# A change to a kernel

A Trainium2 kernel in raw Bass for eight cores. Each change is traced through the code before it is run; then its result is given, and at the end why.

## The kernel

This version passes the check below. Parts that the changes do not touch are left out, as marked.

~~~python
from contextlib import ExitStack
import numpy as np
import concourse.bass as bass
from concourse import mybir
F32 = mybir.dt.float32
F32R = mybir.dt.float32r
BF16 = mybir.dt.bfloat16
I32 = mybir.dt.int32
ALU = mybir.AluOpType
ACT = mybir.ActivationFunctionType
X = mybir.AxisListType.X
NB, L, C = 1, 1024, 128
NCORES, NSEQ = 8, 4
P = 128
T = L // P
H0, E0 = 16, 8
GH = 4
HH = 2 * GH
# ... lines 19 to 21 left out
QB = 16
WIN_SCALE = float(np.float32(1) / np.sqrt(np.float32(E0)))
L1_SCALE = float(E1) ** -0.5
NEG = -1e30
LN_EPS = 1e-5
C_ID, C_KLE, C_JGT, C_BLK, C_CAUS, C_SELA, C_SELB, C_HM, C_HMS, C_H4, C_PICK = (
    0, 128, 256, 384, 512, 768, 896, 1024, 1032, 1040, 1044)
C_N = 1046
W_QKVA, W_QKVS, W_PA, W_OS, W_O, W_1, W_2, W_FC, W_PROJ = 0, 384, 768, 896, 1024, 1152, 1664, 2176, 2688
W_N = 3200
V_G1, V_B1, V_BQA, V_BKA, V_BQS, V_BKS, V_BPA, V_BOS, V_GM, V_BM, V_B1M, V_LNW, V_LNB = (
    0, 1, 2, 3, 4, 5, 6, 7, 8, 9, 10, 14, 18)
V_N = 22
# ... lines 35 to 43 stand in the diff
    + [(f"w1_{f}", "a", (0, 1, 3, 2)[f]) for f in range(FB)] + [("mlp", "v", 0)]
# ... lines 45 to 52 left out
    def __init__(self, sem, per_seq, before=0):
        self.sem, self.per_seq, self.before = sem, per_seq, before
    def __call__(self, b, count):
        return self.sem, b * self.per_seq + (self.before + count)
TQ = T // 2
# ... lines 58 to 63 left out
NPAIR = H1 // 2
# ... lines 65 to 72 left out
def ring_order():
    uses = [("k", 0, 0), ("k", 0, 1), ("q", 0)]
    for i in range(NPAIR + 2):
        p, r, more = i - 1, i - 2, i + 1 < NPAIR
        pair = 0 <= p < NPAIR
# ... lines 78 to 86 left out
        uses += [("t", p, 0, 1)] if pair else []
        uses += [("v", m) for m in range(4, V_AHEAD)] if i == 0 else []
        uses += [("t", p, 4, 1), ("t", p, 4, 0), ("t", p, 3, 1)] if pair else []
# ... lines 90 to 95 stand in the diff
T_ORDER = ((0, 1, 2, 4, 3), (1, 2, 0, 4, 3))
HALF = TQ // 2 * FI
WN = 2 * 3 * P + FI
FP4_STEPS = 18
def program(nc, x, head_w, wv_t, wo_t, wtab, vtab, rtab, ctab, w_gate, w_up, w_down, out):
    with ExitStack() as ctx:
        def sb(name, shape, dt=F32):
            return ctx.enter_context(nc.sbuf_tensor(name, shape, dt))
        def sem(name):
            return ctx.enter_context(nc.semaphore(name))
        def sig(name, per_seq, before=0):
            return Signal(sem(name), per_seq, before)
        cst = sb("cst", [P, C_N])
        vec = sb("vec", [P, V_N])
        row = sb("row", [P, R_N])
        ident = cst[:, C_ID:C_ID + P]
        hmask = cst[:, C_HM:C_HM + HH]
        hmask_s = cst[:, C_HMS:C_HMS + HH]
        gmask = cst[:, C_H4:C_H4 + GH]
        ident_b = sb("ident_b", [P, P], BF16)
        causal_b = sb("causal_b", [P, 2 * P], BF16)
# ... lines 117 to 123 stand in the diff
        bsum = sb("bsum", [P, 1])
# ... lines 125 to 131 left out
        tmp = sb("tmp", [P, T, C])
        st = sb("st", [P, 8, T])
        hst = sb("hst", [P, 5, T])
        xnT = sb("xnT", [P, L])
        xaT = sb("xaT", [P, L])
        wdT = xaT[:, TQ * P:TQ * P + 3 * P].rearrange("p (k n) -> p k n", k=3)
        sumT = sb("sumT", [P, L])
# ... lines 139 to 141 left out
        xc = sumT[:, :].rearrange("p (t c) -> p t c", t=T)
# ... lines 143 to 159 stand in the diff
        nm1 = sb("nm1", [P, 2, 2, TQ])
# ... lines 161 to 166 left out
        with ExitStack() as layer0:
            def sb0(name, shape, dt=F32):
                return layer0.enter_context(nc.sbuf_tensor(name, shape, dt))
# ... lines 170 to 190 stand in the diff
            kT_hi, kT_lo = ([sb1(f"kT_{part}{k}", [P, L], F32R) for k in range(2)] for part in ("hi", "lo"))
            qT_hi, qT_lo = ([sb1(f"qT_{part}{k}", [P, TQ * P], F32R) for k in range(2)] for part in ("hi", "lo"))
# ... lines 193 to 213 left out
        pair = [ctx.enter_context(nc.psum_tensor(f"pair{i}", [P, 2, 512], F32)) for i in range(4)]
# ... lines 215 to 218 left out
        def jflat(name):
            return flat(JOBS[JOB[name]][2])
        def jtiles(name):
            return tiles(JOBS[JOB[name]][2])
        def bank(n):
            return pair[n // 2][:, n % 2, :]
        vec_in = sem("vec_in")
        cst_in = sem("cst_in")
        qkv_in = sem("qkv_in")
        row_in = sem("row_in")
        wts_in = sem("wts_in")
        wstage_in = sem("ffn_weights_in")
        tern_ready = sem("ternary_ready")
# ... lines 232 to 234 left out
        hw_in = sem("hw_in")
        stored = sig("stored", 16)
        pool_const = sem("pool_const")
        filled = sig("filled", len(JOBS))
        by_v = sig("drained_by_vector", sum(e == "v" for _, e, _ in JOBS))
        by_a = sig("drained_by_scalar", sum(e == "a" for _, e, _ in JOBS))
        v_own = sem("v_own")
        stat_in = sig("stat_in", 5)
        rstd_out = sig("rstd_out", 5)
# ... lines 244 to 264 stand in the diff
        lin_pv = sig("lin_pv", 32)
        lin_out = sig("lin_out", T)
        fc_full = sig("fc_filled", T)
# ... lines 268 to 306 left out
        set_pe = sem("setup_pe")
        set_v = sem("setup_v")
        set_a = sem("setup_a")
        ready = sem("result_ready")
        block = ctx.enter_context(nc.Block())
# ... lines 312 to 317 stand in the diff
        def ring_bank(*use):
            return bank(RING_BANKS[RING_AT[use] % 3])
# ... lines 320 to 340 left out
        def v_ready(eng, p):
            tiles_done = (p // 4 + 1) * T
            eng.wait_ge(v_by_a, tiles_done // 2)
            eng.wait_ge(v_by_v, tiles_done // 2)
        @block.sync
        def _(sp):
            sp.dma_start(xs[:, :, :], x.rearrange("(t p) c -> p t c", p=P)).then_inc(x_in.sem, 16)
            sp.dma_start(wts[:, W_PA:W_N], wtab[:, W_PA:W_N]).then_inc(wts_in, 16)
# ... lines 349 to 358 stand in the diff
                sp.dma_start(wnat[:, k, 0:2, :], w[0:2 * P, :].rearrange("(t p) c -> p t c", p=P)).then_inc(wstage_in, 16)
                sp.dma_start(wnat[0:FI - 2 * P, k, 2, :], w[2 * P:FI, :]).then_inc(wstage_in, 16)
            sp.dma_start(xn[:, 6:8, :].rearrange("p t c -> p (t c)"), w_down[:, 0:2 * P]).then_inc(wstage_in, 16)
            sp.dma_start(wdn_rest[:, :], w_down[:, 2 * P:FI]).then_inc(wstage_in, 16)
            sp.wait_ge(ready, 1)
            sp.dma_start(out.rearrange("(t p) c -> p t c", p=P), xdq).then_inc(stored.sem, 16)
            sp.wait_ge(*stored(0, 16))
        @block.gpsimd
        def _(pool):
# ... lines 368 to 382 stand in the diff
                pool.tensor_scalar(above, m, half[:, k:k + 1], None, ALU.is_gt).then_inc(tern_own, 1)
                pool.tensor_scalar(below, m, half[:, 2 + k:3 + k], None, ALU.is_lt).then_inc(tern_own, 1)
# ... lines 385 to 401 stand in the diff
                    if n == 0:
                        pool.wait_ge(*feat(b, 2))
                    if n >= 3:
                        pool.wait_ge(*lin_a(b, 4 * (n - 2)))
# ... lines 406 to 419 stand in the diff
                pick = [cst[:, C_PICK + k:C_PICK + k + 1] for k in range(2)]
# ... lines 421 to 476 left out
        def _(act):
            act.dma_start(vec[:, :], vtab).then_inc(vec_in, 16)
            act.dma_start(cst[:, :], ctab).then_inc(cst_in, 16)
            act.dma_start(wts[:, 0:W_PA], wtab[:, 0:W_PA]).then_inc(qkv_in, 16)
            act.dma_start(row[:, :], rtab.partition_broadcast(P)).then_inc(row_in, 16)
            act.wait_ge(cst_in, 16)
            act.wait_ge(vec_in, 16)
# ... lines 484 to 493 stand in the diff
                full("xaT")
                act.activation(xaT[:, :], jflat("xaT"), ACT.Identity, bias=vec[:, V_B1:V_B1 + 1],
                               scale=vec[:, V_G1:V_G1 + 1]).then_inc(by_a.sem, 1)
                def features(job, neg_part, pos_part, bias, minus_bias, scale):
                    full(job)
                    act.activation(neg_part[:, :], jflat(job), ACT.Relu, bias=minus_bias, scale=-scale)\
                       .then_inc(feat_neg.sem, 1)
# ... lines 501 to 534 stand in the diff
                    act.wait_ge(*fc_full(b, t + 1))
                    act.activation(hid[:, t, :], bank(4 + t % 2), ACT.Gelu, accum_out=hst[:, 0, t:t + 1])\
                       .then_inc(fc_gelu.sem, 1)
                act.wait_ge(*hid_mean(b, 1))
                for t in range(T):
                    ins = act.activation(h_sq[t], hid[:, t, :], ACT.Square, bias=hst[:, 1, t:t + 1],
                                         accum_out=hst[:, 2, t:t + 1])
# ... lines 542 to 548 left out
                act.activation(sumT[:, :], jflat("sumT"), ACT.Identity, bias=bsum[:, 0:1]).then_inc(by_a.sem, 1)
# ... lines 550 to 682 left out
        def _(dve):
            own = [0]
            def bc(ap, n):
                return ap.unsqueeze(2).broadcast_to([P, ap.shape[1], n])
            def bcm(ap, n):
                return ap.unsqueeze(1).broadcast_to([P, n, ap.shape[1]])
# ... lines 689 to 721 left out
            def scale_xn(link, b):
# ... lines 723 to 726 left out
                dve.tensor_scalar(st[:, 4, :], st[:, 7, :], LN_EPS, None, ALU.add).then_inc(stat_in.sem, 1)
            def scale_xa(b):
                dve.wait_ge(*rstd_out(b, 2))
                dve.wait_ge(*xn_ready(b, 1))
                dve.tensor_tensor(xa[:, :, :], xn[:, :, :], bc(st[:, 5, :], C), ALU.mult).then_inc(xn_ready.sem, 1)
            dve.wait_ge(*x_in(0, 16))
            center(slink, 0, 0, xs[:, :, :])
            scale_xn(slink, 0)
# ... lines 735 to 743 stand in the diff
            dve.tensor_tensor(bsum[:, :], vec[:, V_BPA:V_BPA + 1], vec[:, V_BOS:V_BOS + 1], ALU.add).then_inc(set_v, 1)
            dve.wait_ge(set_pe, 1)
            slink(dve.tensor_scalar(half[:, 0:2], bank(7)[:, 0:2], 1.0 / (FF * C), 1e-6, ALU.mult, ALU.add))
            slink(dve.tensor_scalar(half[:, 2:4], half[:, 0:2], -0.5, None, ALU.mult))
            slink(dve.tensor_scalar(half[:, 0:2], half[:, 0:2], 0.5, None, ALU.mult))
            dve.sem_inc(set_v, 3)
            setup_steps = own[0]
            for b in range(NB):
                own[0] = 0
                def link(ins):
                    own[0] += 1
                    ins.then_inc(v_own, 1)
# ... lines 756 to 842 stand in the diff
                        dve.wait_ge(*lin_pv(b, 4 * (s // 4) - 4))
                    dve.tensor_tensor(am[s % 8][:, :, :], bank(s % 4).rearrange("p (j r) -> p j r", j=GH),
                                      bcm(cst[:, C_KLE:C_KLE + P], GH), ALU.mult).then_inc(lin_am.sem, 1)
                def lin_extract(n):
                    at = slice(n * P, (n + 1) * P)
# ... lines 848 to 855 left out
                dve.tensor_scalar(z1[:, :], jflat("den"), 1e-6, None, ALU.add).then_inc(by_v.sem, 1)
# ... lines 857 to 1011 left out
                dve.tensor_tensor(xdq, tmp[:, 0:TQ, :], resid, ALU.add).then_inc(ready, 1)
        @block.tensor
        def _(pe):
# ... lines 1015 to 1021 stand in the diff
                def begin(name):
                    k = before_on_pair(JOB[name])
                    if k is not None:
                        drained(pe, b, JOBS[k][0])
                def end(ins):
                    ins.then_inc(filled.sem, 1)
# ... lines 1028 to 1032 left out
                def wide(name, lhsT, rhs):
                    begin(name)
                    for a in range(2):
                        ins = mm(jflat(name)[:, a * 512:(a + 1) * 512], lhsT, rhs[:, a * 512:(a + 1) * 512])
                    end(ins)
                pe.wait_ge(*xn_ready(b, 2))
# ... lines 1039 to 1051 stand in the diff
                        for a, w in enumerate((W_QKVA, W_QKVS)):
                            at = (t % 4) * 2 * C + a * C
# ... lines 1054 to 1120 stand in the diff
                for n in range(T + 1):
                    if n < T:
# ... lines 1123 to 1125 left out
                        for g in range(4):
                            rows = slice(32 * g, 32 * g + 32)
# ... lines 1128 to 1388 left out
    hw = qk.reshape(2, H1 // 2, 2, E1, C).transpose(0, 3, 1, 2, 4).reshape(P, H1 // 2, 2, C)
# ... lines 1390 to 1404 left out
        tri, full = (f > p) * np.float32(NEG), np.full((P, P), np.float32(NEG))
# ... lines 1406 to 1426 left out
~~~

## The check

Each version is built for the chip and then run in the instruction-level simulator with its race detector on. The run must end, and the outputs must be finite and agree with the reference within bounds. A version can fail by a data race, a semaphore race, a deadlock, NaN or inf, wrong values, a read of memory that it has not written, or a refusal by the build. The simulator fills memory that was never written with NaN and refuses most reads of bytes that still belong to an earlier tile.

## Change 1, to the kernel above

~~~diff
--- before.py
+++ after.py
@@ -35,9 +35,11 @@
 R_BV, R_BO, R_B2 = 0, 256, 384
 R_N = 512
 JOBS = (
-    [("xaT", "a", 0), ("ks", "a", 1), ("qa", "a", 2), ("ka", "v", 3), ("qs", "a", 1), ("xnT", "v", 0),
-     ("v0", "v", 2), ("v1", "v", 3),
-     ("ktok", "a", 2), ("kv", "v", 3),
+    [("xaT", "a", 0), ("ka", "v", 1), ("qa", "v", 2), ("ks", "a", 3)]
+    + [(f"KT{t}", "av"[t % 2], t) for t in range(4)]
+    + [("qs", "a", 0)]
+    + [(f"QT{t}", "av"[t % 2], (t + 1) % 4) for t in range(4)]
+    + [("xnT", "v", 1), ("v0", "v", 3), ("v1", "v", 2),
      ("den", "v", 2), ("inter", "a", 3),
      ("sumT", "a", 0), ("fT_0", "a", 1), ("mixed", "v", 2), ("fT_1", "a", 3), ("fT_2", "a", 0), ("fT_3", "a", 1),
      ("ffn", "a", 3), ("hT", "a", 2)]
@@ -90,6 +92,7 @@
         uses += [("v", m) for m in v_tiles_of(i)]
         uses += [("x", name) for name in X_AT.get(i, ())]
     return uses
+VPAD = 24 + 32 * H0
 RING = ring_order()
 RING_AT = {use: at for at, use in enumerate(RING)}
 RING_BANKS = (4, 5, 7)
@@ -117,7 +120,7 @@
         sel = [cst[:, C_SELA:C_SELA + P], cst[:, C_SELB:C_SELB + P]]
         neg = sb("neg", [P, P])
         mhalf = sb("mhalf", [P, T])
-        bqa_m = sb("bqa_m", [P, HH])
+        bqa_s = sb("bqa_s", [P, 1])
         bqs_s = sb("bqs_s", [P, 1])
         bqs_neg = sb("bqs_neg", [P, 1])
         bks_neg = sb("bks_neg", [P, 1])
@@ -143,17 +146,25 @@
         wnat = xn[:, 0:2 * 3, :].rearrange("p (k t) c -> p k t c", k=2)
         wdn_rest = sb("wdn_rest", [P, FI - 2 * P])
         wstage = ((xn[:, :, :].rearrange("p t c -> p (t c)"), slice(0, T * C)), (wdn_rest[:, :], slice(T * C, WN)))
+        with ExitStack() as splits:
+            qa_hi, qa_lo, ka_hi, ka_lo = (splits.enter_context(nc.sbuf_tensor(name, [P, L], F32R))
+                                          for name in ("qa_hi", "qa_lo", "ka_hi", "ka_lo"))
         probs = sb("probs", [P, 12 * 512])
         quarter = [probs[:, k * 512:(k + 1) * 512].rearrange("p (j r) -> p j r", j=GH) for k in range(12)]
-        pr, ext = quarter[0:3] + quarter[11:12], quarter[10]
+        ext = quarter[10]
         am = quarter[0:8]
-        ptc, ptp = quarter[3:5] + quarter[7:8], quarter[5:7] + quarter[8:9]
+        pr = quarter[0:3]
+        whole = quarter[3:9]
+        sum_flat = sumT[:, :].rearrange("p (k j r) -> p k j r", k=2, j=GH)
+        own_p = quarter[9:12] + [sum_flat[:, k, :, :] for k in range(2)]
         nmx = sb("nmx", [P, 4, GH])
-        den = sb("den", [P, 4, GH])
-        rdn = sb("rdn", [P, 4, GH])
+        den = sb("den", [P, 2, H0])
+        rdn = sb("rdn", [P, H0])
+        rdT_w = sb("rdT_w", [P, P])
         red = sb("red", [P, P])
-        poke = sb("poke", [P, 4])
         red2 = sb("red2", [P, P])
+        with ExitStack() as selectors:
+            pick_rep = selectors.enter_context(nc.sbuf_tensor("pick_rep", [P, 4, 4, P], F32R))
         hw = sb("hw", [P, H1 // 2, 2, C])
         wv = sb("wv", [P, H1 * E1])
         wo = sb("wo", [P, NPAIR, C])
@@ -170,21 +181,24 @@
             wts = sb0("wts", [P, W_N])
             wfc = wts[:, W_FC:W_FC + FF]
             wproj = wts[:, W_PROJ:W_PROJ + FF].rearrange("p (f n) -> p f n", f=FB)
+            with ExitStack() as window:
+                KT, QT = ([window.enter_context(nc.sbuf_tensor(f"{name}{t}", [P, L], F32R)) for t in range(4)]
+                          for name in ("KT", "QT"))
             big = sb0("big", [P, 8 * L])
             big0, big1 = big[:, 0:4 * L], big[:, 4 * L:8 * L]
-            qam = big[:, :].rearrange("p (n j r) -> p n j r", n=T, j=HH)
             h1T = big0[:, :].rearrange("p (f r) -> p f r", f=FB)
             hid = big0[:, :].rearrange("p (t n) -> p t n", t=T)
             hidT = big1[:, :].rearrange("p (f r) -> p f r", f=FB)
             h_sq = [big1[:, t * 512:(t + 1) * 512] for t in range(T)]
             work = sb0("work", [P, 10 * L])
-            kaT, qf, kf, z0, z1, z2, z3, interT, ktok_, state_ = (work[:, k * L:(k + 1) * L] for k in range(10))
+            rdenT, qf, kf, z0, z1, z2, z3, interT, ktok_, state_ = (work[:, k * L:(k + 1) * L] for k in range(10))
             ktok, state = (w.rearrange("p (t c) -> p t c", t=T) for w in (ktok_, state_))
             val = sb0("val", [P, T, 2 * C])
-            rdenT = kaT
             winT = sb0("winT", [P, L])
             linT = sb0("linT", [P, L])
-            vdiff = interT.rearrange("p (t c) -> p t c", t=T)
+            v_pad = sb0("v_pad", [P, 3, VPAD])
+            vd_pad = sb0("vd_pad", [P, 2, VPAD])
+            own_p = own_p + [linT[:, 0:GH * P].rearrange("p (j r) -> p j r", j=GH)]
         if True:
             def sb1(name, shape, dt=F32):
                 return ctx.enter_context(nc.sbuf_tensor(name, shape, dt))
@@ -244,21 +258,32 @@
         xn_ready = sig("xn_ready", 5)
         feat_neg = sig("feat_neg", 2)
         feat_exp = sig("feat_exp", 2)
-        feat = sig("features", 3)
-        state_step = sig("state_step", T - 2)
+        feat = sig("features", 2)
+        den_in = sig("denominator_products", 1)
+        state_step = sig("state_step", T - 1)
         win_scores = sig("win_scores", 32)
         win_max = sig("win_max", 32)
         win_exp = sig("win_exp", 32)
-        win_rden = sig("win_rden", 32)
-        win_norm = sig("win_norm", 32)
+        win_rden = sig("win_rden", T)
+        win_rd = sig("win_rden_transposed", T)
+        win_rdT = sig("win_rdenT_ready", T)
         win_tr = sig("win_tr", 32)
-        win_pt = sig("win_pt", 32)
-        win_pc = sig("win_pc", 32)
-        masked_q = sig("masked_q", 1)
+        win_w_a = sig("win_probsT_by_scalar", 16)
+        win_w_v = sig("win_probsT_by_vector", 16)
+        win_own = sig("win_own_masked", 32)
+        v_padded = sig("v_padded", 2 * T - 1)
+        kv_out = sig("kv_products", 2)
+        kv_full = sig("kv_filled", 2)
+        ktok_full = sig("ktok_filled", 2)
+        ktok_out = sig("ktok_ready", 2)
+        scan_out = sig("key_sums", 1)
+        split_hi = sig("split_hi", 2)
+        zero_reps = sem("selectors_zeroed")
+        reps = sem("selectors_ready")
+        wq_scaled = sem("wq_scaled")
         xb_ready = sig("xb_ready", 1)
-        vdiff_ready = sig("vdiff_ready", 1)
         qfm_ready = sig("qfm_ready", T)
-        win_pv = sig("win_pv", 32)
+        win_pv = sig("win_pv", T)
         win_out = sig("win_out", T)
         lin_a = sig("lin_a", 32)
         lin_am = sig("lin_am", 32)
@@ -312,6 +337,13 @@
         def drained(eng, b, name):
             k = JOB[name]
             eng.wait_ge(*(by_v if JOBS[k][1] == "v" else by_a)(b, drained_count(k)))
+        def win_ready(eng, u):
+            eng.wait_ge(*(win_w_v if u % 2 else win_w_a)(0, u // 2 + 1))
+        def pad_window(ap, h):
+            at = 24 + 32 * h - 8 * (h % GH)
+            return ap[:, at:at + 32]
+        def pad_heads(ap):
+            return ap[:, 24:24 + 32 * H0].rearrange("p (h z) -> p h z", z=32)[:, :, 0:E0]
         def scores_of(j, h):
             at = 512 if j == 0 else 0
             return flat(h)[:, at:at + WIDTH[j]]
@@ -349,10 +381,11 @@
             sp.wait_ge(x_in.sem, 16)
             sp.wait_ge(wts_in, 16)
             sp.wait_ge(row_in, 16)
-            sp.dma_start(hw[:, :, :, :], head_w).then_inc(hw_in, 16)
             sp.dma_start(wv[:, :], wv_t).then_inc(hw_in, 16)
             for k in range(2):
                 sp.dma_start(wo[k * E1:(k + 1) * E1, :, :], wo_t[:, k * NPAIR:(k + 1) * NPAIR, :]).then_inc(hw_in, 16)
+            drained(sp, 0, "QT3")
+            sp.dma_start(hw[:, :, :, :], head_w).then_inc(hw_in, 16)
             sp.wait_ge(xb_ready.sem, 1)
             drained(sp, 0, "xnT")
             for k, w in enumerate((w_gate, w_up)):
@@ -368,15 +401,19 @@
             pool.memset(mhalf[:, :], -0.5).then_inc(pool_const, 1)
             pool.memset(ones[:, :], 1.0).then_inc(pool_const, 1)
             pool.memset(neg[:, :], NEG).then_inc(pool_const, 1)
-            pool.wait_ge(pool_const, 3)
+            pool.memset(pick_rep[:, :, :, :].bitcast(F32), 0.0).then_inc(zero_reps, 1)
+            pool.memset(v_pad[:, :, :], 0.0).then_inc(pool_const, 1)
+            pool.memset(vd_pad[:, :, :], 0.0).then_inc(pool_const, 1)
+            pool.wait_ge(pool_const, 5)
             def rstd(b, k, dst, src):
                 pool.wait_ge(*stat_in(b, k + 1))
                 pool.tensor_tensor(dst, src, mhalf[:, :], ALU.pow).then_inc(rstd_out.sem, 1)
-            def first_norms(b):
-                rstd(b, 0, st[:, 3, :], st[:, 2, :])
-                rstd(b, 1, st[:, 5, :], st[:, 4, :])
-            first_norms(0)
-            pool.wait_ge(set_v, 15)
+            rstd(0, 0, st[:, 3, :], st[:, 2, :])
+            pool.wait_ge(qkv_in, 16)
+            wq = wts[:, W_QKVA:W_QKVA + C]
+            pool.tensor_scalar(wq, wq, WIN_SCALE, 0.0, ALU.mult, ALU.add).then_inc(wq_scaled, 1)
+            rstd(0, 1, st[:, 5, :], st[:, 4, :])
+            pool.wait_ge(set_v, 8)
             for k, w in enumerate((W_FC, W_PROJ)):
                 m = wts[:, w:w + FF]
                 above, below = ((linT, sumT)[k][:, n * FF:(n + 1) * FF] for n in range(2))
@@ -385,17 +422,6 @@
                 pool.wait_ge(tern_own, 2 * (k + 1))
                 pool.tensor_tensor(m, above, below, ALU.subtract).then_inc(tern_ready, 1)
             for b in range(NB):
-                steps = [0]
-                def step(ins):
-                    steps[0] += 1
-                    ins.then_inc(p_own.sem, 1)
-                def link(ins):
-                    step(ins)
-                    pool.wait_ge(*p_own(b, steps[0]))
-                drained(pool, b, "v1")
-                pool.wait_ge(row_in, 16)
-                pool.tensor_tensor(vdiff[:, 1:T, :], val[:, 1:T, 0:C], val[:, 0:T - 1, 0:C], ALU.subtract)\
-                    .then_inc(vdiff_ready.sem, 1)
                 pool.tensor_tensor(xa[:, :, :], xn[:, :, :], row[:, R_BO:R_BO + C].unsqueeze(1)
                                    .broadcast_to([P, T, C]), ALU.add).then_inc(xb_ready.sem, 1)
                 def mask_queries(n):
@@ -406,14 +432,43 @@
                     pool.tensor_tensor(qfm[n % 3], qf[:, n * P:(n + 1) * P].unsqueeze(1).broadcast_to([P, GH, P]),
                                        gmask.unsqueeze(2).broadcast_to([P, GH, P]), ALU.mult)\
                         .then_inc(qfm_ready.sem, 1)
-                for s in range(4 * T):
-                    if s in (12, 18, 24):
-                        mask_queries((s - 12) // 6)
-                    pool.wait_ge(*win_rden(b, s + 1))
-                    p = pr[s % 4]
-                    pool.tensor_tensor(p[:, :, :], p[:, :, :],
-                                       rdn[:, s % 4, :].unsqueeze(2).broadcast_to([P, GH, P]),
-                                       ALU.mult).then_inc(win_norm.sem, 1)
+                def pad_values(n):
+                    if n == 0:
+                        drained(pool, b, "v1")
+                    if n >= 2:
+                        pool.wait_ge(*win_pv(b, n - 1))
+                    heads = lambda t: val[:, t, 0:C].rearrange("p (h e) -> p h e", e=E0)
+                    if n:
+                        pool.tensor_tensor(pad_heads(vd_pad[:, n % 2, :]), heads(n), heads(n - 1), ALU.subtract)\
+                            .then_inc(v_padded.sem, 1)
+                    pool.tensor_copy(pad_heads(v_pad[:, n % 3, :]), heads(n)).then_inc(v_padded.sem, 1)
+                def win_mask(u):
+                    win_ready(pool, u)
+                    if u >= 6:
+                        pool.wait_ge(*win_pv(b, (u - 6) // 4 + 1))
+                    pool.tensor_tensor(own_p[u % 6], whole[u % 6],
+                                       cst[:, C_KLE:C_KLE + P].unsqueeze(1).broadcast_to([P, GH, P]), ALU.mult)\
+                        .then_inc(win_own.sem, 1)
+                def state_sums():
+                    pool.wait_ge(*kv_out(b, 2))
+                    pool.tensor_copy(state[:, 1, :], tmp[:, 0, :]).then_inc(state_step.sem, 1)
+                    for n in range(2, T):
+                        pool.wait_ge(*state_step(b, n - 1))
+                        pool.tensor_tensor(state[:, n, :], state[:, n - 1, :], tmp[:, n - 1, :], ALU.add)\
+                            .then_inc(state_step.sem, 1)
+                for n in range(T + 1):
+                    if n < T:
+                        pad_values(n)
+                    for u in range(4 * n - 3, 4 * n + 1):
+                        if 0 <= u < 4 * T:
+                            win_mask(u)
+                    if n in (2, 3, 4):
+                        mask_queries(n - 2)
+                    if n == 5:
+                        pool.wait_ge(*scan_out(b, 1))
+                        pool.tensor_tensor(z2[:, :], z0[:, :], qf[:, :], ALU.mult).then_inc(den_in.sem, 1)
+                    if n == 6:
+                        state_sums()
                 for n in range(3, T):
                     mask_queries(n)
                 rstd(b, 2, hst[:, 4, :], hst[:, 3, :])
@@ -484,10 +539,16 @@
             for dst, src, n in ((ident_b, C_ID, P), (causal_b, C_CAUS, 2 * P)):
                 act.activation(dst[:, :], cst[:, src:src + n], ACT.Copy).then_inc(set_a, 1)
             act.wait_ge(wts_in, 16)
+            id4 = ident.rearrange("p (g t e) -> p t g e", t=4, e=E0)
+            act.wait_ge(zero_reps, 1)
+            for k, reps_of in enumerate(((0, 1), (2, 3), (0, 2), (1, 3))):
+                to = pick_rep[:, k, :, :].rearrange("p t (g r e) -> p t g r e", r=4, e=E0)
+                for rep in reps_of:
+                    act.activation(to[:, :, :, rep, :], id4, ACT.Copy).then_inc(reps, 1)
             for k, w in enumerate((W_FC, W_PROJ)):
                 act.activation(gate[:, 4 * k:4 * k + 4, :].rearrange("p t c -> p (t c)"), wts[:, w:w + FF], ACT.Abs,
                                accum_out=rsum[:, k:k + 1]).then_inc(abs_sums, 1)
-            act.wait_ge(set_v, 12)
+            act.wait_ge(set_v, 5)
             for b in range(NB):
                 def full(name):
                     act.wait_ge(*filled(b, JOB[name] + 1))
@@ -501,34 +562,57 @@
                     act.activation(pos_part[:, :], jflat(job), ACT.Relu, bias=bias, scale=scale).then_inc(by_a.sem, 1)
                     act.wait_ge(*feat_neg(b, 1 if job == "ks" else 2))
                     act.activation(neg_part[:, :], neg_part[:, :], ACT.Exp, scale=-1.0).then_inc(feat_exp.sem, 1)
+                def split_hi_part(name, hi, bias):
+                    full(name)
+                    act.activation(hi[:, :], jflat(name), ACT.Identity, bias=bias).then_inc(split_hi.sem, 1)
+                def copy_rep(name, dst):
+                    full(name)
+                    act.activation(dst[:, :], jflat(name), ACT.Copy).then_inc(by_a.sem, 1)
+                split_hi_part("ka", ka_hi, vec[:, V_BKA:V_BKA + 1])
+                split_hi_part("qa", qa_hi, bqa_s[:, 0:1])
                 features("ks", z2, z3, vec[:, V_BKS:V_BKS + 1], bks_neg[:, 0:1], 1.0)
-                full("qa")
-                for j in range(HH):
-                    ins = act.activation(qam[:, 0:T // 2, j, :], jtiles("qa")[:, 0:T // 2, :], ACT.Identity,
-                                         bias=bqa_m[:, j:j + 1], scale=hmask_s[:, j:j + 1])
-                ins.then_inc(by_a.sem, 1)
+                copy_rep("KT0", KT[0])
+                copy_rep("KT2", KT[2])
                 features("qs", z0, z1, bqs_s[:, 0:1], bqs_neg[:, 0:1], WIN_SCALE)
-                full("ktok")
-                act.activation(ktok[:, :, :], jtiles("ktok"), ACT.Copy).then_inc(by_a.sem, 1)
-                def copy_transposed(s):
-                    act.wait_ge(*win_tr(b, s + 1))
-                    if s >= 3:
-                        act.wait_ge(*win_pv(b, s - 2))
-                    act.activation(ptp[s % 3][:, :, :].rearrange("p j r -> p (j r)"), bank(4 + s % 2), ACT.Copy)\
-                       .then_inc(win_pc.sem, 1)
-                for s in range(4 * T):
-                    if s >= 3:
-                        copy_transposed(s - 3)
-                    act.wait_ge(*win_max(b, s + 1))
-                    if s >= 4:
-                        act.wait_ge(*win_tr(b, s - 3))
-                    S = pair[s % 2][:, :, :].rearrange("p a n -> p (a n)").rearrange("p (j k) -> p j k", j=GH)
+                copy_rep("QT0", QT[0])
+                copy_rep("QT2", QT[2])
+                def win_whole(u):
+                    act.wait_ge(*win_tr(b, u + 1))
+                    if u >= 6:
+                        act.wait_ge(*win_pv(b, (u - 6) // 4 + 1))
+                    act.activation(whole[u % 6].rearrange("p j r -> p (j r)"), bank(6), ACT.Copy).then_inc(win_w_a.sem, 1)
+                def win_exps(u):
+                    act.wait_ge(*win_max(b, u + 1))
+                    if u >= 3:
+                        act.wait_ge(*win_tr(b, u - 2))
+                    S = pair[u % 3][:, :, :].rearrange("p a n -> p (a n)").rearrange("p (j k) -> p j k", j=GH)
                     for j in range(GH):
-                        ins = act.activation(pr[s % 4][:, j, :], S[:, j, P:2 * P], ACT.Exp,
-                                             bias=nmx[:, s % 4, j:j + 1], accum_out=den[:, s % 4, j:j + 1])
+                        h = GH * (u % 4) + j
+                        ins = act.activation(pr[u % 3][:, j, :], S[:, j, P:2 * P], ACT.Exp,
+                                             bias=nmx[:, u % 4, j:j + 1], accum_out=den[:, u // 4 % 2, h:h + 1])
                     ins.then_inc(win_exp.sem, 1)
-                for s in range(4 * T - 3, 4 * T):
-                    copy_transposed(s)
+                def win_rdenT(n):
+                    act.wait_ge(*win_rd(b, n + 1))
+                    if n:
+                        act.wait_ge(*win_out(b, n))
+                    act.activation(rdT_w[:, :], bank(6)[:, 0:P], ACT.Copy).then_inc(win_rdT.sem, 1)
+                for n in range(T + 1):
+                    if n:
+                        win_exps(4 * n - 1)
+                        win_whole(4 * n - 2)
+                    if n < T:
+                        win_exps(4 * n)
+                    if n:
+                        win_rdenT(n - 1)
+                    if n in (2, 3):
+                        act.wait_ge(*ktok_full(b, n - 1))
+                        at = slice(4 * (n - 2), 4 * (n - 1))
+                        act.activation(ktok[:, at, :], bank(6).rearrange("p (t c) -> p t c", t=4), ACT.Copy)\
+                           .then_inc(ktok_out.sem, 1)
+                    if n < T:
+                        win_exps(4 * n + 1)
+                        win_whole(4 * n)
+                        win_exps(4 * n + 2)
                 full("inter")
                 act.activation(interT[:, P:L], jflat("inter")[:, P:L], ACT.Copy).then_inc(by_a.sem, 1)
                 for t in range(T):
@@ -735,9 +819,7 @@
             scale_xa(0)
             dve.wait_ge(cst_in, 16)
             dve.wait_ge(vec_in, 16)
-            for j in range(HH):
-                dve.tensor_tensor(bqa_m[:, j:j + 1], hmask_s[:, j:j + 1], vec[:, V_BQA:V_BQA + 1], ALU.mult)\
-                   .then_inc(set_v, 1)
+            dve.tensor_scalar(bqa_s[:, :], vec[:, V_BQA:V_BQA + 1], WIN_SCALE, None, ALU.mult).then_inc(set_v, 1)
             dve.tensor_scalar(bqs_s[:, :], vec[:, V_BQS:V_BQS + 1], WIN_SCALE, None, ALU.mult).then_inc(set_v, 1)
             dve.tensor_scalar(bqs_neg[:, :], vec[:, V_BQS:V_BQS + 1], -WIN_SCALE, None, ALU.mult).then_inc(set_v, 1)
             dve.tensor_scalar(bks_neg[:, :], vec[:, V_BKS:V_BKS + 1], -1.0, None, ALU.mult).then_inc(set_v, 1)
@@ -756,87 +838,91 @@
                     dve.wait_ge(v_own, setup_steps + own[0])
                 def full(name):
                     dve.wait_ge(*filled(b, JOB[name] + 1))
-                full("qa")
-                for j in range(HH):
-                    ins = dve.tensor_scalar(qam[:, T // 2:T, j, :], jtiles("qa")[:, T // 2:T, :],
-                                            hmask_s[:, j:j + 1], bqa_m[:, j:j + 1], ALU.mult, ALU.add)
-                ins.then_inc(masked_q.sem, 1)
-                full("ka")
-                dve.tensor_scalar(kaT[:, :], jflat("ka"), vec[:, V_BKA:V_BKA + 1], None, ALU.add)\
-                   .then_inc(by_v.sem, 1)
-                for k, (pos_part, ee, ff) in enumerate(((z3, z2, kf), (z1, z0, qf))):
-                    if k:
-                        full("xnT")
-                        dve.tensor_copy(xnT[:, :], jflat("xnT")).then_inc(by_v.sem, 1)
-                    dve.wait_ge(*feat_exp(b, k + 1))
+                def split_lo_part(k, name, lo, hi, bias):
+                    dve.wait_ge(*split_hi(b, k))
+                    dve.scalar_tensor_tensor(lo[:, :], jflat(name), bias, hi[:, :], ALU.add, ALU.subtract)\
+                       .then_inc(by_v.sem, 1)
+                def copy_rep(name, dst):
+                    full(name)
+                    dve.tensor_copy(dst[:, :], jflat(name)).then_inc(by_v.sem, 1)
+                def feature(k, pos_part, ee, ff):
+                    dve.wait_ge(*feat_exp(b, k))
                     dve.scalar_tensor_tensor(ff[:, :], ee[:, :], 0.0001, pos_part[:, :], ALU.add, ALU.add)\
                        .then_inc(feat.sem, 1)
+                split_lo_part(1, "ka", ka_lo, ka_hi, vec[:, V_BKA:V_BKA + 1])
+                split_lo_part(2, "qa", qa_lo, qa_hi, bqa_s[:, 0:1])
+                copy_rep("KT1", KT[1])
+                copy_rep("KT3", KT[3])
+                feature(1, z3, z2, kf)
+                copy_rep("QT1", QT[1])
+                copy_rep("QT3", QT[3])
+                full("xnT")
+                dve.tensor_copy(xnT[:, :], jflat("xnT")).then_inc(by_v.sem, 1)
+                feature(2, z1, z0, qf)
                 dve.wait_ge(row_in, 16)
                 for k in range(2):
                     full(f"v{k}")
                     dve.tensor_tensor(val[:, 4 * k:4 * k + 4, :],
                                       jflat(f"v{k}").rearrange("p (t n) -> p t n", n=2 * C),
                                       bcm(row[:, R_BV:R_BV + 2 * C], 4), ALU.add).then_inc(by_v.sem, 1)
-                def beside_window(s):
-                    if s == 4:
-                        full("kv")
-                        dve.tensor_tensor(tmp[:, 0:T - 1, :], jtiles("kv")[:, 0:T - 1, :],
-                                          bcm(cst[:, C_BLK:C_BLK + P], T - 1), ALU.mult).then_inc(by_v.sem, 1)
-                    if s == 5:
-                        drained(dve, b, "kv")
-                        link(dve.tensor_copy(state[:, 1, :], tmp[:, 0, :]))
-                    n = s - 4
-                    if 2 <= n < T:
-                        if n > 2:
-                            dve.wait_ge(*state_step(b, n - 2))
-                        dve.tensor_tensor(state[:, n, :], state[:, n - 1, :], tmp[:, n - 1, :], ALU.add)\
-                           .then_inc(state_step.sem, 1)
-                    if s == T + 4:
-                        dve.wait_ge(*feat(b, 2))
-                        link(dve.tensor_tensor_scan(z0[:, :], kf[:, :], kf[:, :], 0.0, ALU.add, ALU.bypass))
-                    if s == T + 5:
-                        dve.tensor_tensor(z2[:, :], z0[:, :], qf[:, :], ALU.mult).then_inc(feat.sem, 1)
-                def scores_there(s):
-                    dve.wait_ge(*win_scores(b, s + 1))
-                def win_front(s):
-                    n = s // 4
-                    S = pair[s % 2][:, :, :].rearrange("p a n -> p (a n)").rearrange("p (j k) -> p j k", j=GH)
-                    if s < 4:
-                        scores_there(s)
-                        own[0] += 1
-                        dve.memset(poke[:, s:s + 1], 0.0).then_inc(v_own, 1)
-                    before = S[:, :, 0:P] if n else bcm(neg[:, :], GH)
-                    link(dve.copy_predicated(S[:, :, P:2 * P], bcm(cst[:, C_JGT:C_JGT + P].bitcast(I32), GH), before))
-                    dve.tensor_reduce(nmx[:, s % 4, :], S[:, :, P:2 * P], X, ALU.max, negate=True)\
+                def win_merge(u):
+                    dve.wait_ge(*win_scores(b, u + 1))
+                    S = pair[u % 3][:, :, :].rearrange("p a n -> p (a n)").rearrange("p (j k) -> p j k", j=GH)
+                    before = S[:, :, 0:P] if u >= 4 else bcm(neg[:, :], GH)
+                    own[0] += 1
+                    dve.copy_predicated(S[:, :, P:2 * P], bcm(cst[:, C_JGT:C_JGT + P].bitcast(I32), GH), before)\
+                       .then_inc(v_own, 1)
+                    return own[0]
+                def win_maxima(u, merged):
+                    dve.wait_ge(v_own, setup_steps + merged)
+                    S = pair[u % 3][:, :, :].rearrange("p a n -> p (a n)").rearrange("p (j k) -> p j k", j=GH)
+                    dve.tensor_reduce(nmx[:, u % 4, :], S[:, :, P:2 * P], X, ALU.max, negate=True)\
                        .then_inc(win_max.sem, 1)
-                def win_recip(s):
-                    dve.wait_ge(*win_exp(b, s + 1))
-                    dve.reciprocal(rdn[:, s % 4, :], den[:, s % 4, :]).then_inc(win_rden.sem, 1)
-                def win_mask(s):
-                    dve.wait_ge(*win_pc(b, s + 1))
-                    if s >= 3:
-                        dve.wait_ge(*win_pv(b, s - 2))
-                    if s + 4 < 4 * T:
-                        scores_there(s + 4)
-                    dve.tensor_tensor(ptc[s % 3][:, :, :], ptp[s % 3][:, :, :], bcm(cst[:, C_KLE:C_KLE + P], GH),
-                                      ALU.mult).then_inc(win_pt.sem, 1)
+                def win_whole(u):
+                    dve.wait_ge(*win_tr(b, u + 1))
+                    if u >= 6:
+                        dve.wait_ge(*win_pv(b, (u - 6) // 4 + 1))
+                    dve.tensor_copy(whole[u % 6].rearrange("p j r -> p (j r)"), bank(6)).then_inc(win_w_v.sem, 1)
+                def win_recip(n):
+                    dve.wait_ge(*win_exp(b, 4 * n + 4))
+                    link(dve.reciprocal(rdn[:, :], den[:, n % 2, :]))
+                    dve.tensor_copy(red[:, :].rearrange("p (h e) -> p h e", e=E0), bc(rdn[:, :], E0)).then_inc(win_rden.sem, 1)
+                def win_norm(n):
+                    dve.wait_ge(*win_pv(b, n + 1))
+                    dve.wait_ge(*win_rdT(b, n + 1))
+                    dve.tensor_tensor(winT[:, n * P:(n + 1) * P], bank(7)[:, 0:P], rdT_w[:, :], ALU.mult)\
+                       .then_inc(win_out.sem, 1)
+                def kv_evac(k):
+                    dve.wait_ge(*kv_full(b, k + 1))
+                    m = 4 - k
+                    dve.tensor_tensor(tmp[:, 4 * k:4 * k + m, :], bank(6)[:, 0:m * P].rearrange("p (t c) -> p t c", t=m),
+                                      bcm(cst[:, C_BLK:C_BLK + P], m), ALU.mult).then_inc(kv_out.sem, 1)
+                for n in range(T + 1):
+                    if n >= 1:
+                        win_whole(4 * n - 3)
+                    if n < T:
+                        win_maxima(4 * n, win_merge(4 * n))
+                    if n:
+                        win_recip(n - 1)
+                    if n < T:
+                        merged = win_merge(4 * n + 1)
+                    if n:
+                        win_whole(4 * n - 1)
+                    if n in (4, 5):
+                        kv_evac(n - 4)
+                    if n < T:
+                        win_maxima(4 * n + 1, merged)
+                        win_maxima(4 * n + 2, win_merge(4 * n + 2))
+                        win_maxima(4 * n + 3, win_merge(4 * n + 3))
+                    if n:
+                        win_norm(n - 1)
+                    if n == 4:
+                        dve.tensor_tensor_scan(z0[:, :], kf[:, :], kf[:, :], 0.0, ALU.add, ALU.bypass)\
+                           .then_inc(scan_out.sem, 1)
                 def pick(n):
                     link(dve.tensor_tensor(ext[:, :, :], bank(6 + n % 2).rearrange("p (j r) -> p j r", j=GH),
                                            bc(gmask, P), ALU.mult))
                     return ext[:, :, :].rearrange("p j r -> p r j")
-                def win_extract(n):
-                    dve.wait_ge(*win_pv(b, 4 * n + 4))
-                    dve.tensor_reduce(winT[:, n * P:(n + 1) * P], pick(n), X, ALU.add).then_inc(win_out.sem, 1)
-                for s in range(4 * T + 6):
-                    if 4 <= s < 4 * T + 4:
-                        win_mask(s - 4)
-                    if s < 4 * T:
-                        win_front(s)
-                    if 1 <= s <= 4 * T:
-                        win_recip(s - 1)
-                    if s >= 9 and s % 4 == 1:
-                        win_extract(s // 4 - 2)
-                    beside_window(s)
                 def lin_evac(s):
                     dve.wait_ge(*lin_a(b, s + 1))
                     if s >= 8:
@@ -1015,7 +1101,7 @@
             def mm(o, lhsT, rhs, start=True, stop=True, **kw):
                 return pe.matmul(o, lhsT, rhs, start=start, stop=stop, **kw)
             pe.wait_ge(cst_in, 16)
-            pe.wait_ge(pool_const, 3)
+            pe.wait_ge(pool_const, 5)
             pe.wait_ge(abs_sums, 2)
             mm(bank(7)[:, 0:2], ones[:, :], rsum[:, :]).then_inc(set_pe, 1)
             for b in range(NB):
@@ -1039,13 +1125,28 @@
                 transpose_tiles("xaT", xa)
                 drained(pe, b, "xaT")
                 pe.wait_ge(qkv_in, 16)
+                def replicate(name, t, k, hi, lo):
+                    begin(name)
+                    for a in range(2):
+                        at = slice(a * 512, (a + 1) * 512)
+                        mm(jflat(name)[:, at], pick_rep[:, k, t, :], hi[:, at], stop=False)
+                        ins = mm(jflat(name)[:, at], pick_rep[:, k + 1, t, :], lo[:, at], start=False)
+                    end(ins)
+                wide("ka", wts[:, W_QKVA + C:W_QKVA + 2 * C], xaT)
+                pe.wait_ge(wq_scaled, 1)
+                wide("qa", wts[:, W_QKVA:W_QKVA + C], xaT)
                 wide("ks", wts[:, W_QKVS + C:W_QKVS + 2 * C], xaT)
-                wide("qa", wts[:, W_QKVA:W_QKVA + C], xaT)
-                pe.wait_ge(set_v, 15)
-                wide("ka", wts[:, W_QKVA + C:W_QKVA + 2 * C], xaT)
+                pe.wait_ge(reps, 8)
+                drained(pe, b, "ka")
+                for t in range(4):
+                    replicate(f"KT{t}", t, 2, ka_hi, ka_lo)
                 wide("qs", wts[:, W_QKVS:W_QKVS + C], xaT)
+                drained(pe, b, "qa")
+                for t in range(4):
+                    if t == 2:
+                        pe.wait_ge(set_v, 8)
+                    replicate(f"QT{t}", t, 0, qa_hi, qa_lo)
                 transpose_tiles("xnT", xn)
-                pe.wait_ge(*masked_q(b, 1))
                 for k in range(2):
                     begin(f"v{k}")
                     for t in range(4 * k, 4 * k + 4):
@@ -1054,67 +1155,91 @@
                             ins = mm(jflat(f"v{k}")[:, at:at + C], xaT[:, t * P:(t + 1) * P],
                                      wts[:, w + 2 * C:w + 3 * C])
                     end(ins)
-                def chunk_products(s):
-                    if s == 0:
-                        begin("ktok")
+                def win_qk(u):
+                    n, g = u // 4, u % 4
+                    if u < 3:
+                        drained(pe, b, ("QT3", "xnT", "v1")[u])
+                        if u == 0:
+                            drained(pe, b, "QT2")
+                    else:
+                        pe.wait_ge(*win_exp(b, u - 2))
+                    S = pair[u % 3][:, :, :].rearrange("p a n -> p (a n)").rearrange("p (j k) -> p j k", j=GH)
+                    lo = (n - 1) * P if n else 0
+                    rows = slice(32 * g, 32 * g + 32)
+                    for j in range(GH):
+                        ins = mm(S[:, j, (0 if n else P):2 * P], QT[j][rows, n * P:(n + 1) * P], KT[j][rows, lo:(n + 1) * P])
+                    ins.then_inc(win_scores.sem, 1)
+                def win_transpose(u):
+                    pe.wait_ge(*win_exp(b, u + 1))
+                    n = u // 4
+                    if u == 0:
+                        drained(pe, b, "v0")
+                    elif u % 4 == 0 and n in (2, 3):
+                        pe.wait_ge(*ktok_out(b, n - 1))
+                    elif u % 4 == 0 and n in (4, 5):
+                        pe.wait_ge(*kv_out(b, n - 3))
+                    elif u % 4 == 0:
+                        pe.wait_ge(*win_rdT(b, n))
+                    else:
+                        win_ready(pe, u - 1)
+                    for j in range(GH):
+                        ins = pe.transpose(bank(6)[:, j * P:(j + 1) * P], pr[u % 3][:, j, :], ident)
+                    ins.then_inc(win_tr.sem, 1)
+                def win_transpose_rden(n):
+                    pe.wait_ge(*win_rden(b, n + 1))
+                    win_ready(pe, 4 * n + 3)
+                    pe.transpose(bank(6)[:, 0:P], red[:, :], ident).then_inc(win_rd.sem, 1)
+                def win_values(n):
+                    pe.wait_ge(*win_own(b, 4 * n + 4))
+                    pe.wait_ge(*v_padded(b, 2 * n + 1))
+                    if n:
+                        pe.wait_ge(*win_out(b, n))
+                    parts = ((vd_pad[:, n % 2, :], own_p), (v_pad[:, (n - 1) % 3, :], whole)) if n else ((v_pad[:, 0, :], own_p),)
+                    for j in range(GH):
+                        for k, (v, p) in enumerate(parts):
+                            for g in range(4):
+                                ins = mm(bank(7)[32 * g:32 * g + 32, 0:P], pad_window(v, GH * g + j),
+                                         p[(4 * n + g) % 6][:, j, :], start=(j == 0 and k == 0),
+                                         stop=(j == GH - 1 and k == len(parts) - 1), skip_group_check=True)
+                    ins.then_inc(win_pv.sem, 1)
+                def key_products(n):
+                    pe.wait_ge(*win_rdT(b, n))
+                    if n in (2, 3):
                         pe.wait_ge(*feat(b, 1))
-                        for t in range(T):
-                            ins = pe.transpose(jtiles("ktok")[:, t, :], kf[:, t * P:(t + 1) * P], ident)
-                        end(ins)
-                    if s == 2:
-                        begin("kv")
-                        drained(pe, b, "ktok")
-                        for n in range(T - 1):
-                            ins = mm(jtiles("kv")[:, n, :], ktok[:, n, :], val[:, n, C:2 * C])
-                        end(ins)
-                for s in range(4 * T + 5):
-                    if s < 2:
-                        drained(pe, b, ("xnT", "qs")[s])
-                    if s == 5:
-                        drained(pe, b, "kv")
-                    if s < 4 * T:
-                        n, g = s // 4, s % 4
-                        rows, j0 = slice(64 * (g // 2), 64 * (g // 2) + 64), GH * (g % 2)
-                        if s >= 2:
-                            pe.wait_ge(*win_exp(b, s - 1))
-                        S = pair[s % 2][:, :, :].rearrange("p a n -> p (a n)").rearrange("p (j k) -> p j k", j=GH)
-                        lo = (n - 1) * P if n else 0
-                        for j in range(GH):
-                            ins = mm(S[:, j, (0 if n else P):2 * P], qam[rows, n, j0 + j, :], kaT[rows, lo:(n + 1) * P])
-                        ins.then_inc(win_scores.sem, 1)
-                    chunk_products(s)
-                    t = s - 3
-                    if 0 <= t < 4 * T:
-                        pe.wait_ge(*win_norm(b, t + 1))
-                        if t >= 2:
-                            pe.wait_ge(*win_pc(b, t - 1))
-                        for j in range(GH):
-                            ins = pe.transpose(bank(4 + t % 2)[:, j * P:(j + 1) * P], pr[t % 4][:, j, :], ident)
-                        ins.then_inc(win_tr.sem, 1)
-                    u = s - 5
-                    if 0 <= u < 4 * T:
-                        n, g = u // 4, u % 4
-                        pe.wait_ge(*win_pt(b, u + 1))
-                        if u == 4:
-                            pe.wait_ge(*vdiff_ready(b, 1))
-                        if g == 0 and n >= 2:
-                            pe.wait_ge(*win_out(b, n - 1))
-                        o = bank(6 + n % 2)[32 * g:32 * g + 32, :]
-                        ch = slice(32 * g, 32 * g + 32)
-                        own_part = ptc[u % 3][:, :, :].rearrange("p j r -> p (j r)")
-                        whole = ptp[u % 3][:, :, :].rearrange("p j r -> p (j r)")
-                        if n:
-                            mm(o, vdiff[:, n, ch], own_part, stop=False)
-                            ins = mm(o, val[:, n - 1, ch], whole, start=False)
-                        else:
-                            ins = mm(o, val[:, n, ch], own_part)
-                        ins.then_inc(win_pv.sem, 1)
-                pe.wait_ge(*feat(b, 3))
+                        for t in range(4 * (n - 2), 4 * (n - 1)):
+                            ins = pe.transpose(bank(6)[:, t % 4 * P:(t % 4 + 1) * P], kf[:, t * P:(t + 1) * P], ident)
+                        ins.then_inc(ktok_full.sem, 1)
+                    else:
+                        pe.wait_ge(*ktok_out(b, 2))
+                        for t in range(4 * (n - 4), min(T - 1, 4 * (n - 3))):
+                            ins = mm(bank(6)[:, t % 4 * P:(t % 4 + 1) * P], ktok[:, t, :], val[:, t, C:2 * C])
+                        ins.then_inc(kv_full.sem, 1)
+                for n in range(T + 1):
+                    if n < T:
+                        win_qk(4 * n)
+                        win_qk(4 * n + 1)
+                    if n:
+                        win_transpose(4 * n - 2)
+                    if n < T:
+                        win_qk(4 * n + 2)
+                    if n:
+                        win_transpose(4 * n - 1)
+                        win_transpose_rden(n - 1)
+                    if n in (2, 3, 4, 5):
+                        key_products(n)
+                    if n < T:
+                        win_qk(4 * n + 3)
+                        win_transpose(4 * n)
+                    if n:
+                        win_values(n - 1)
+                    if n < T:
+                        win_transpose(4 * n + 1)
+                pe.wait_ge(*den_in(b, 1))
                 pe.wait_ge(*win_exp(b, 4 * T))
                 wide("den", cst[:, C_BLK:C_BLK + P], z2)
                 pe.wait_ge(*win_out(b, T))
                 begin("inter")
-                pe.wait_ge(*state_step(b, T - 2))
+                pe.wait_ge(*state_step(b, T - 1))
                 for n in range(1, T):
                     ins = mm(jtiles("inter")[:, n, :], state[:, n, :], qf[:, n * P:(n + 1) * P])
                 end(ins)
~~~

### Trace

1. Hunks in order.
- JOBS: ka, qa, ks move to pairs 1, 2, 3. KT0..3 and QT0..3 are added, xnT, v0, v1 change pair, ktok and kv leave.
- VPAD = 24 + 512 = 536.
- bqa_m becomes bqa_s.
- `splits` (qa_hi..ka_lo, 16 KiB) lies under probs. `selectors` (pick_rep, 8 KiB) lies under hw. `window` (KT, QT, 32 KiB) lies under big.
- own_p uses quarters 9..11, sumT and linT. v_pad and vd_pad are new.
- Semaphores: vdiff_ready, masked_q, win_norm, win_pt, win_pc leave. win_own, v_padded, den_in, split_hi, reps, wq_scaled and others come.
- SP: the head_w load waits for QT3.
- Pool: wq scaling, `set_v` 8, removed waits before the xa write, padding, masking, state sums.
- ACT, DVE, PE: the window is rewritten, and the setup waits move.

2. Setup counts. DVE increments set_v for bqa_s, bqs_s, bqs_neg, bks_neg and bsum, giving 5. Then `dve.sem_inc(set_v, 3)` gives 8. The old sums were 12 and 15. The constants 5 and 8 agree.

3. Do the drain counts match JOBS order? Scalar jobs: xaT, ks, KT0, KT2, qs, QT0, QT2, inter; ACT issues them in that order. Vector jobs: ka, qa, KT1, KT3, QT1, QT3, xnT, v0, v1, den; DVE matches.

4. Are the selectors right? id4 column 32g+8t+e goes to column (g, r, e) of pick_rep[:, k, t]. KT uses k = 2 (hi in r 0, 2) and 3 (lo in r 1, 3). QT uses k = 0 (hi in r 0, 1) and 1 (lo in r 2, 3). The 32-row product is therefore hi·hi + hi·lo + lo·hi + lo·lo for head 4g+t, and `QT[j][rows, ...]` with rows 32g takes head 4g+j. Correct. The zero fill is ordered by `act.wait_ge(zero_reps, 1)` and PE reads after `reps` 8.

5. Aliases. probs is first written by win_exps(0), which waits on win_max, hence on win_qk(0), which PE issues after the last replicate; matmuls complete in program order. hw lands after `drained(sp, 0, "QT3")`, so after every read of pick_rep. The exact size of hw depends on H1, whose line is left out.

6. Padded values. Window start for h = 4g+j is 24+32h−8j, so the head's data sits at offset 8j; the largest end is 480+32 = 512 < 536. Neighbouring heads fall outside the 32 columns. win_values(n) computes v(n−1)·whole + (v(n)−v(n−1))·own, which is the window sum. `start` at j = 0, k = 0 is per quadrant g, so one clear per quadrant; closed.

7. Window order. PE at n = 1 issues qk4, qk5, tr2, qk6, tr3, rden0, qk7, tr4, values(0), tr5. values(0) needs win_own 4, from whole 0..3, whose transposes are already issued. whole(6) waits for win_pv 1, which comes before tr6. At n = 8 only tr30, tr31, rden7 and values(7) remain. No cycle is seen.

8. Removed Pool waits. Before, `drained(pool, b, "v1")` and `pool.wait_ge(row_in, 16)` stood ahead of the write of xa. Both are gone; now `pool.tensor_tensor(xa[:, :, :], xn[:, :, :], row[:, R_BO:R_BO + C]...` comes straight after the ternary loop. What does Pool hold by then? It has pool_const 5, stat_in, qkv_in, set_v 8 and tern_own. Is row loaded? row is filled by the ACT-queue DMA that increments row_in. DVE waits for row_in only at v0, far after its `sem_inc(set_v, 3)`; SP waits for it, but its wv and wo loads signal hw_in, for which Pool does not wait here. qkv_in comes from the preceding DMA on the same queue, and the Trainium skill's DMA page says completion is not FIFO per issuing engine. So Pool's read of row and the DMA's write are unordered.

9. The same instruction's write. PE reads xa in `transpose_tiles("xaT", xa)` after xn_ready 2. Does set_v 8 imply those transposes are done? set_v 8 needs set_pe 1, raised by the bank 7 matmul that PE issues before them, and DVE's setup, which waits for nothing from the transposes. No. Nothing orders Pool's overwrite of xa after PE's read; the old wait on v1 did that. The later pad_values(0) wait for v1 comes too late, after the write. A second race in one instruction.

10. Bank 7. PE's setup matmul writes bank(7)[:, 0:2]; DVE reads it in `slink(dve.tensor_scalar(half[:, 0:2], bank(7)[:, 0:2], ...`. Before, `pe.wait_ge(set_v, 15)` stood ahead of ka, the first job on pair 3 (banks 6 and 7). Now ks is first on pair 3, and `pe.wait_ge(set_v, 8)` stands in the QT loop at t == 2. What does PE hold at `wide("ks", ...)`? It has xn_ready 2 (before the read in DVE order), the xaT drain (ACT passed only set_v 5, before the read) and wq_scaled (raised by Pool before its own set_v wait). begin("ks") would find no earlier job on pair 3; the body of before_on_pair is left out, but no listed job precedes it there. So ks's write to bank 7 and DVE's read are unordered too. The Trainium skill's PSUM page says a TensorE write beside a VectorE access of the same bank and quadrant is a collision that the hardware does not arbitrate.

11. Other new accesses. In-place scaling of wq is waited for by `pe.wait_ge(wq_scaled, 1)`. own_p in sumT and linT follows Pool's own ternary use, and win_ready lies between. state_sums waits for kv_out 2 and chains on state_step to 7, which inter requires. These close.

12. Weighing. Three unordered pairs stand on printed lines: row (DMA write against Pool read), xa (PE read against Pool write) and bank 7 (DVE read against PE write). None depends on a particular schedule for its lack of order. If the accesses happened to fall well, the values would be right, but the race detector is on. A value fault from an early xa overwrite or an unloaded row would be met only after the race. The forecast is a data race, most likely reported at xa, row or bank 7 in the setup phase.

Verdict before the run: it fails with a data race (chance of passing: 4 in 100).

### Result

The version failed with a data race.

~~~text
PsumBankConflict: PSUM bank conflict (core 0): PE WRITE(pair3) and the earlier DVE READ(pair3) both use PSUM bank 7, partitions 0-31, and nothing orders them: the earlier instruction is DVE instruction #17 and engine PE is only synchronized with DVE instructions through #16.
Prior Instruction I-1186 : DVE TensorScalarPtr wait:S[setup_pe]>=1 out=[dt.float32@half_set:[[4, 128], [1, 2]]] in=[dt.float32@pair3_set+512:[[1024, 128], [1, 2]], 0.0000152587890625, 0.000001] op0=AluOpType.mult reverse0=False op1=AluOpType.add reverse1=False apply_transpose=False is_tensor_scalar_addr=False is_scalar_tensor_tensor=False is_tensor_tensor_scan=False negate_second_output=False  update:S[v_own]++1
Current Instruction I-2119 :  PE Matmult out=[dt.float32@pair3_set+512:[[1024, 128], [1, 512]]] in=[dt.float32@xaT_set+512:[[1024, 128], [1, 512]], dt.float32@wts_set+512:[[3200, 128], [1, 128]]] start_tensor_calc=True stop_tensor_calc=True tile_size=(128, 128) tile_position=(0, 0)  update:S[filled]++1
Prior Instruction Traceback:
  File
~~~

## Trying a fix

Step 10 found it: PE I-2119 is the second half of `ks` in bank 7, unordered with DVE I-1186, instruction #17. PE needs `set_v` 8 before `ks`. Steps 8 and 9 require `row_in` and the `xaT` drain before Pool rewrites `xa`.

~~~diff
--- before.py
+++ after.py
@@ -423,4 +423,6 @@
                 pool.tensor_tensor(m, above, below, ALU.subtract).then_inc(tern_ready, 1)
             for b in range(NB):
+                drained(pool, b, "xaT")
+                pool.wait_ge(row_in, 16)
                 pool.tensor_tensor(xa[:, :, :], xn[:, :, :], row[:, R_BO:R_BO + C].unsqueeze(1)
                                    .broadcast_to([P, T, C]), ALU.add).then_inc(xb_ready.sem, 1)
@@ -1136,4 +1138,5 @@
                 pe.wait_ge(wq_scaled, 1)
                 wide("qa", wts[:, W_QKVA:W_QKVA + C], xaT)
+                pe.wait_ge(set_v, 8)
                 wide("ks", wts[:, W_QKVS + C:W_QKVS + 2 * C], xaT)
                 pe.wait_ge(reps, 8)
@@ -1144,6 +1147,4 @@
                 drained(pe, b, "qa")
                 for t in range(4):
-                    if t == 2:
-                        pe.wait_ge(set_v, 8)
                     replicate(f"QT{t}", t, 0, qa_hi, qa_lo)
                 transpose_tiles("xnT", xn)
~~~

`set_v` 8 follows DVE's bank 7 read and needs only the `set_pe` increment that PE issued earlier, so the moved wait closes no cycle. The `xaT` drain follows PE's reads of `xa`, and `row_in` covers the DMA; neither waits on later Pool work. No space or count changes. The risk is a hidden overlap in left-out aliases such as `qfm`, or a fault in the rewritten window; its printed waits appear consistent. Chance of passing: 77 in 100.

The patched version failed with a data race.

~~~text
RaceCondition: Single-core race (core 0)
WRITE(sumT) without proper synchronization with prior op READ(sumT) which is Pool instruction #20, but this WRITE is only synchronized with Pool instructions through #19.
Prior Instruction I-96 :  PL TensorTensor wait:S[ternary_own]>=4 out=[dt.float32@wts_set+2688:[[3200, 128], [1, 512]]] in=[dt.float32@sumT_set:[[1024, 128], [1, 512]], dt.float32@sumT_set+512:[[1024, 128], [1, 512]]] op=AluOpType.subtract  update:S[ternary_ready]++1
Current Instruction I-111 :  PL TensorTensor wait:S[win_probsT_by_vector]>=2 out=[dt.float32@sumT_set:[[1024, 128], [1, 512]]] in=[dt.float32@probs_set+3072:[[6144, 128], [1, 512]], dt.float32@cst_set+128:[[1046, 128], [0, 4], [1, 128]]] op=AluOpType.mult  update:S[win_own_masked]++1
~~~

### A second try, on top of the first

The bank 7 fault is gone and another that it hid now shows. Pool's I-96, instruction #20, still reads both halves of `sumT` for `W_PROJ`; its increment of `ternary_ready` has no waiter on Pool. I-111 is `win_mask(3)`: the new `own_p` list puts entry 3 in `sumT`, and its wait on `win_probsT_by_vector` 2 orders only the source. `ternary_own` 4 proves Pool instructions through #19, not the subtraction that follows. Program order alone left this write-after-read open, contrary to step 11. `win_mask(5)` writes `linT` in the same way. A repair has to wait until both subtractions complete before any mask. Waiting for `tern_ready` 2 on Pool right after the ternary loop serves both buffers and leaves the aliases in place.

~~~diff
--- before.py
+++ after.py
@@ -423,4 +423,5 @@
                 pool.tensor_tensor(m, above, below, ALU.subtract).then_inc(tern_ready, 1)
             for b in range(NB):
+                pool.wait_ge(tern_ready, 2)
                 drained(pool, b, "xaT")
                 pool.wait_ge(row_in, 16)
~~~

Both increments come from Pool's two earlier subtractions, so the wait can be met and takes in instruction #20 before `win_mask(3)`. It adds no increment and no storage. Later rewrites of `own_p` wait for `win_pv`, which follows PE's reads, and the printed reuse of `red`, `rdn` and `z0` is ordered through waits on later work. The remaining risk is another alias or a lost transitive wait in left-out code after the window. Chance of passing: 77 in 100.

The patched version passed the check.

The two patched versions differ only in the wait for `tern_ready`, so the last run shows that this wait removes the `sumT` report. The other repairs came in together; no run shows the need of Pool's two other waits by itself, and the patched version was not run on a chip. They cure the faults without undoing the change. Pool's write of `xa` and its padding now wait for both subtractions, an overlap that a wait inside `win_mask` would keep. "`win_mask(5)` writes `linT` in the same way" is false: `tern_own` 4 already covers the `linT` subtraction. `win_mask(4)` is the other exposed writer, into `sumT`. So a repair need not hold back every mask for both subtractions: only the second one has to be covered, before `win_mask(3)`.

## Why change 1 failed

Accesses of two engines to one PSUM bank and quadrant must be ordered, as step 10 and the message say. Before the change, `pe.wait_ge(set_v, 15)` stood ahead of ka, then the first job on pair 3. After it, ks is the first job there, and the wait for `set_v` 8 comes only before QT2, so nothing holds ks back until DVE has read the sums in bank 7.

A chip would be exposed: overlapping accesses raise an error and spoil reads, and ks landing first would replace the sums that `half` needs. How often they meet was not measured.

For sumT the rule is that a compute engine's rewrite of a buffer needs a wait or an explicit drain that covers its last reader's completion, on Pool's own queue too. Before the change `own_p` did not exist and the window's probability tiles (`pr`, `ptc`, `ptp`) lay in probs alone. On a chip this pair is less exposed: both instructions span the same 128 partitions, and the Trainium skill's GPSIMD page says that each core starts the next instruction after its own share of the last. By that account the wait for `tern_ready` answers the check's rule more than a fault that a chip is shown to meet.

The trace in hindsight. Step 10 decided it and names the pair first reported.

Steps 8 and 9 named two further unordered pairs, on row and xa. Neither message reports them. The patched version orders both: Pool waits for `row_in` 16 and for the xaT drain before it writes xa.

Step 11 gives a false reason where it closes sumT with "win_ready lies between. ... These close." `win_ready` waits for `win_w_a` or `win_w_v`, whose printed chain for u = 3 and 4, the first window writes to sumT, waits neither for `tern_ready` nor for any Pool count raised after the second subtract; that subtract's completion rests there on issue order alone. The run of the first patch reported this pair at u = 3. For linT the step's conclusion stands: its subtract precedes the two comparisons that `tern_own` 4 counts, and Pool waits for that count.

Step 12 counted three pairs; with sumT there are four on printed lines. Step 1 is loose where it says that qa moves to pair 2: qa was on pair 2 already, and only its draining engine changes. The other counts hold: set_v 5 and 8, largest window end 512. Step 10's before_on_pair remark and step 5's hw size rest partly on left-out lines.

To carry over. When jobs are re-dealt over PSUM pairs, find the new first writer of each bank and check that the wait guarding an earlier setup read of that bank stands before that writer, not before the old one. When a buffer is given a second use, look for a wait or an explicit drain that covers the completion of its last reader, directly or through a chain of other waits, even on the same engine.
